# Prologue rebalanced across ACT, DVE and Pool: sink and key-weight preparation, key statistics, query-weight residual, two WG evacuations and first-tile query work moved, with their semaphores

A Trainium2 kernel in raw Bass, reviewed for correctness before it was run.

## The reference

~~~python
import numpy as np
import jax
import jax.numpy as jnp
def _softmax(x, axis=-1):
    return jax.nn.softmax(x, axis=axis)
def _gelu(x):
    return jax.nn.gelu(x, approximate=True)
def _silu(x):
    return jax.nn.silu(x)
def _sigmoid(x):
    return jax.nn.sigmoid(x)
def _layernorm(x, axis=-1, eps=1e-05):
    m = jnp.mean(x, axis=axis, keepdims=True)
    v = jnp.var(x, axis=axis, keepdims=True)
    return (x - m) / jnp.sqrt(v + eps)
def _scatter_add(tgt, idx, src, axis=0):
    return tgt.at[idx].add(src)
def _segment_sum(src, seg, n):
    return jax.ops.segment_sum(src, seg, n)
kernel_name = 'mk_seq_postln_d1_jaxref_r8_a3535d'
def setup_inputs(seed: int=0):
    np.random.seed(seed)
    _w = jnp.asarray
    def _L0_attn_setup():
        import jax, jax.numpy as jnp
        import numpy as np
        H = 16
        D = 128
        M = 16
        ROPE = 64
        THETA = 10000.0
        WIN = 64
        CAP = 50.0
        G = 4
        HID = 256
        QC = 64
        INTER = 256
        def rope_cache(t):
            inv = 1.0 / THETA ** (jnp.arange(0, ROPE, 2, dtype=jnp.float32) / ROPE)
            ang = jnp.arange(t, dtype=jnp.float32)[:, None] * inv[None, :]
            return (jnp.cos(ang), jnp.sin(ang))
        def apply_partial_rope(x, cos, sin):
            x1 = x[..., :ROPE // 2]
            x2 = x[..., ROPE // 2:ROPE]
            rest = x[..., ROPE:]
            return jnp.concatenate([x1 * cos - x2 * sin, x1 * sin + x2 * cos, rest], axis=-1)
        def rmsnorm(x, w, eps=1e-06):
            return x * jax.lax.rsqrt(jnp.mean(x * x, axis=-1, keepdims=True) + eps) * w
        def attend(scores, mask, sink, v, sub):
            b, h, t, _ = scores.shape
            logits = jnp.where(mask, scores, jnp.float32(-1e+30))
            sink_col = jnp.broadcast_to(sink[None, :, None, None], (b, h, t, 1))
            probs = jax.nn.softmax(jnp.concatenate([logits, sink_col], axis=-1), axis=-1)[..., :-1]
            return jnp.einsum(sub, probs, v)
        key = jax.random.key(seed)
        ks = jax.random.split(key, 12)
        s = 0.02
        return {'h': jax.random.normal(ks[0], (2, 256, HID), dtype=jnp.float32), 'Wq_c': jax.random.normal(ks[1], (HID, QC), dtype=jnp.float32) * s, 'Wq_up': jax.random.normal(ks[2], (QC, H * D), dtype=jnp.float32) * s, 'Wk': jax.random.normal(ks[3], (HID, D), dtype=jnp.float32) * s, 'Wv': jax.random.normal(ks[4], (HID, D), dtype=jnp.float32) * s, 'W_comp': jax.random.normal(ks[5], (M * HID, D), dtype=jnp.float32) * s, 'q_norm_w': jnp.ones((D,), dtype=jnp.float32), 'k_norm_w': jnp.ones((D,), dtype=jnp.float32), 'sink': jnp.zeros((H,), dtype=jnp.float32), 'Wg': jax.random.normal(ks[6], (G, H // G * D, INTER), dtype=jnp.float32) * s, 'Wo': jax.random.normal(ks[7], (G * INTER, HID), dtype=jnp.float32) * s}
    _L0_attn_in = _L0_attn_setup()
    def _L0_ffn_setup():
        import jax, jax.numpy as jnp
        import numpy as np
        B, S, D_IN, D_OUT = (4, 256, 256, 256)
        EPS = 1e-10
        key = jax.random.key(seed)
        kx, kw, kb = jax.random.split(key, 3)
        x = jax.random.normal(kx, (B, S, D_IN), dtype=jnp.float32)
        weight = jax.random.normal(kw, (D_OUT, D_IN), dtype=jnp.float32) * 0.02
        bias = jax.random.normal(kb, (D_OUT,), dtype=jnp.float32) * 0.02
        return {'x': x, 'weight': weight, 'bias': bias}
    _L0_ffn_in = _L0_ffn_setup()
    _d = {'L0_attn_h': _L0_attn_in['h'], 'L0_attn_Wq_c': _L0_attn_in['Wq_c'], 'L0_attn_Wq_up': _L0_attn_in['Wq_up'], 'L0_attn_Wk': _L0_attn_in['Wk'], 'L0_attn_Wv': _L0_attn_in['Wv'], 'L0_attn_W_comp': _L0_attn_in['W_comp'], 'L0_attn_q_norm_w': _L0_attn_in['q_norm_w'], 'L0_attn_k_norm_w': _L0_attn_in['k_norm_w'], 'L0_attn_sink': _L0_attn_in['sink'], 'L0_attn_Wg': _L0_attn_in['Wg'], 'L0_attn_Wo': _L0_attn_in['Wo'], 'L0_ffn_weight': _L0_ffn_in['weight'], 'L0_ffn_bias': _L0_ffn_in['bias']}
    _x0 = _d['L0_attn_h']
    _d['L0_attn_h'] = jax.random.normal(jax.random.fold_in(jax.random.key(seed), 1), (2, 1024, 256), dtype=_x0.dtype)
    del _x0
    return _d
def reference(L0_attn_h, L0_attn_Wq_c, L0_attn_Wq_up, L0_attn_Wk, L0_attn_Wv, L0_attn_W_comp, L0_attn_q_norm_w, L0_attn_k_norm_w, L0_attn_sink, L0_attn_Wg, L0_attn_Wo, L0_ffn_weight, L0_ffn_bias):
    def _L0_attn_ref(h, Wq_c, Wq_up, Wk, Wv, W_comp, q_norm_w, k_norm_w, sink, Wg, Wo):
        import jax, jax.numpy as jnp
        import numpy as np
        H = 16
        D = 128
        M = 16
        ROPE = 64
        THETA = 10000.0
        WIN = 64
        CAP = 50.0
        G = 4
        HID = 256
        QC = 64
        INTER = 256
        def rope_cache(t):
            inv = 1.0 / THETA ** (jnp.arange(0, ROPE, 2, dtype=jnp.float32) / ROPE)
            ang = jnp.arange(t, dtype=jnp.float32)[:, None] * inv[None, :]
            return (jnp.cos(ang), jnp.sin(ang))
        def apply_partial_rope(x, cos, sin):
            x1 = x[..., :ROPE // 2]
            x2 = x[..., ROPE // 2:ROPE]
            rest = x[..., ROPE:]
            return jnp.concatenate([x1 * cos - x2 * sin, x1 * sin + x2 * cos, rest], axis=-1)
        def rmsnorm(x, w, eps=1e-06):
            return x * jax.lax.rsqrt(jnp.mean(x * x, axis=-1, keepdims=True) + eps) * w
        def attend(scores, mask, sink, v, sub):
            b, h, t, _ = scores.shape
            logits = jnp.where(mask, scores, jnp.float32(-1e+30))
            sink_col = jnp.broadcast_to(sink[None, :, None, None], (b, h, t, 1))
            probs = jax.nn.softmax(jnp.concatenate([logits, sink_col], axis=-1), axis=-1)[..., :-1]
            return jnp.einsum(sub, probs, v)
        b, t, _ = h.shape
        cos, sin = rope_cache(t)
        q = (h @ Wq_c @ Wq_up).reshape(b, t, H, D).transpose(0, 2, 1, 3)
        q = rmsnorm(apply_partial_rope(q, cos, sin), q_norm_w)
        k_sw = rmsnorm(apply_partial_rope(h @ Wk, cos, sin), k_norm_w)
        v_sw = h @ Wv
        nb = t // M
        ck = rmsnorm(h.reshape(b, nb, M * HID) @ W_comp, k_norm_w)
        scale = 1.0 / jnp.sqrt(jnp.float32(D))
        pos = jnp.arange(t)
        blk_end = jnp.arange(nb) * M + (M - 1)
        valid = blk_end[None, :] < pos[:, None]
        c_scores = jnp.einsum('bhtd,bnd->bhtn', q, ck) * scale
        c_out = attend(c_scores, valid[None, None], sink, ck, 'bhtn,bnd->bhtd')
        sw_scores = jnp.einsum('bhtd,bsd->bhts', q, k_sw) * scale
        sw_scores = CAP * jnp.tanh(sw_scores / CAP)
        sw_mask = (pos[None, :] <= pos[:, None]) & (pos[:, None] - pos[None, :] < WIN)
        sw_out = attend(sw_scores, sw_mask[None, None], sink, v_sw, 'bhts,bsd->bhtd')
        ao = (c_out + sw_out).transpose(0, 2, 1, 3).reshape(b, t, G, H // G * D)
        inter = jnp.einsum('btgf,gfi->btgi', ao, Wg)
        return inter.reshape(b, t, G * INTER) @ Wo
    def _L0_ffn_ref(x, weight, bias):
        import jax, jax.numpy as jnp
        import numpy as np
        B, S, D_IN, D_OUT = (4, 256, 256, 256)
        EPS = 1e-10
        scale = jnp.mean(jnp.abs(weight))
        w_t = jnp.clip(jnp.round(weight / (scale + EPS)), -1.0, 1.0)
        w_ste = weight + jax.lax.stop_gradient(w_t * scale - weight)
        return jnp.einsum('bsi,oi->bso', x, w_ste) + bias
    x = L0_attn_h
    x = _layernorm(x + _L0_attn_ref(x, L0_attn_Wq_c, L0_attn_Wq_up, L0_attn_Wk, L0_attn_Wv, L0_attn_W_comp, L0_attn_q_norm_w, L0_attn_k_norm_w, L0_attn_sink, L0_attn_Wg, L0_attn_Wo), axis=-1)
    x = _layernorm(x + _L0_ffn_ref(x, L0_ffn_weight, L0_ffn_bias), axis=-1)
    return x
_drawn_inputs = setup_inputs
def setup_inputs(seed=0):
    import zlib
    import numpy as np
    out = dict(_drawn_inputs(seed))
    spreads = {'L0_attn_q_norm_w': (1.0, 0.6), 'L0_attn_k_norm_w': (1.0, 0.6), 'L0_attn_sink': (0.0, 2.0)}
    factors = {'L0_attn_Wk': 3.495, 'L0_attn_Wv': 2.779, 'L0_ffn_bias': 2.848}
    for name, (base, spread) in spreads.items():
        noise = np.random.default_rng([zlib.crc32(name.encode()), seed]).standard_normal(out[name].shape)
        drawn = base * np.exp(spread * noise) if base else spread * noise
        out[name] = jnp.asarray(drawn.astype(out[name].dtype))
    for name, factor in factors.items():
        out[name] = (out[name] * factor).astype(out[name].dtype)
    return out
~~~

## The kernel before

This version passed the check below.

Parts that the change does not touch are left out, as marked.

~~~python
from contextlib import ExitStack
import concourse.bass as bass
import numpy as np
from concourse import mybir
BATCH, SEQ, HID = 2, 1024, 256
HEADS, D, QC = 16, 128, 64
BLK, WIN = 16, 64
ROPE = 64
GROUPS, INTER = 4, 256
CAP = 50.0
P = 128
NT = BATCH * SEQ // P
SPREAD = 2.0 ** 3.5
TPB = SEQ // P
NBLK = SEQ // BLK
PAIRS = HEADS // 2
KC = HID // P
VW = D + 1
SPAN = WIN + SEQ
SCALE = float(D) ** -0.5
TAB = 2 * ROPE
MASKED = -1e30
SUB = 8
CHUNKS = BATCH * TPB
# ... lines 25 to 38 left out
def build(nc, h, wqc, wqup, wk, wv, wcomp, qnw, knw, sink, wg, wo, fw, fb, rope_t, block_t, window_t, out):
    f32, bf16, i32 = mybir.dt.float32, mybir.dt.bfloat16, mybir.dt.int32
    f32r, f16 = mybir.dt.float32r, mybir.dt.float16
    ALU, ACT, AX = mybir.AluOpType, mybir.ActivationFunctionType, mybir.AxisListType
# ... lines 43 to 45 left out
    with ctx:
        def sb(name, shape, dt=f32):
            return ctx.enter_context(nc.sbuf_tensor(name, shape, dt))
        def over(name, shape, dt=f32):
            with nc.sbuf_tensor(name, shape, dt) as room:
                return room
        def sem(name):
            return ctx.enter_context(nc.semaphore(name))
        H = sb("H", [P, NT, HID])
# ... lines 55 to 62 left out
        V = sb("V", [P, 2 * NT, VW])
# ... lines 64 to 68 left out
        CW = sb("CW", [P, CHUNKS, HID])
# ... lines 70 to 81 left out
        cw_rows = nc.dram_tensor("cw_rows", (BATCH * NBLK, HEADS * HID), f32).ap()
# ... lines 83 to 91 left out
        K = room_K[:, :].rearrange("p (t d) -> p t d", d=D)
# ... lines 93 to 113 left out
        E = part(room_comp, 0, "p (c a q) -> p c a q", c=2, q=WIN)
# ... lines 115 to 133 left out
        PS = ctx.enter_context(nc.psum_tensor("PS", [P, 8 * 512], f32))
# ... lines 135 to 148 left out
        s_fs, s_fw = sem("s_fs"), sem("s_fw")
        s_tot, s_unit, s_cks, s_ckn, s_small2, s_win, s_fth = (sem(n) for n in (
            "s_tot", "s_unit", "s_cks", "s_ckn", "s_small2", "s_win", "s_fth"))
        s_sm, s_e, s_keep = sem("s_sm"), sem("s_e"), sem("s_keep")
        s_cwa, s_cwd, s_cww, s_cwr = sem("s_cwa"), sem("s_cwd"), sem("s_cww"), sem("s_cwr")
        s_setp, s_sets, s_setd = sem("s_setp"), sem("s_sets"), sem("s_setd")
        s_setn, s_sink, s_below, s_cka = sem("s_setn"), sem("s_sink"), sem("s_below"), sem("s_cka")
        p_q, p_sw, p_cs, p_o, p_pv, p_ct, p_xt, p_f = (sem(n) for n in (
            "p_q", "p_sw", "p_cs", "p_o", "p_pv", "p_ct", "p_xt", "p_f"))
        a_sq, a_tanh, a_es, a_ec, a_qt, a_ct, a_at, a_xt, a_out = (sem(n) for n in (
            "a_sq", "a_tanh", "a_es", "a_ec", "a_qt", "a_ct", "a_at", "a_xt", "a_out"))
        d_nq, d_nl, g_rs = sem("d_nq"), sem("d_nl"), sem("g_rs")
        d_red, d_qn, d_rope, d_add, d_cmax, d_rc, d_ql, d_ao, d_fr, d_y, d_xl, d_x1, d_out, d_al = (sem(n) for n in (
# ... lines 162 to 170 left out
        def ffn_bank(mid):
            return bank(6)[:, 0:HID] if mid else bank(6)[:, HID:2 * HID]
        def wait(eng, s, value):
            if value > 0:
                eng.wait_ge(s, value)
# ... lines 176 to 181 left out
        for n in (0, 2, 4, 6):
            order += [("KV", n), ("KV", n + 1)] + [("H", n + 4 + m) for m in range(2) if n < 4]
        G_H, G_KV = ([order.index((name, n)) for n in range(8)] for name in ("H", "KV"))
        NAMES = ("CK", 1), ("XC", 4), ("KT", 4), ("CKT", 1), ("WG", 8), ("SC", 1), ("FS", 1), ("WE", 8), ("CW", 8), ("FT", 1)
        starts = dict(zip((n for n, _ in NAMES), np.cumsum([16] + [c for _, c in NAMES]).tolist()))
        G_CK, G_XC, G_KT, G_CKT, G_WG, G_SC, G_FS, G_WE, G_CW, G_FT = starts.values()
        by_scalar = [g % 2 == 0 or G_WG <= g < G_WG + 8 if g < G_CW else g - G_CW not in (2, 4, 6) for g in range(G_FT + 1)]
        by_scalar[G_CK], by_scalar[G_SC], by_scalar[G_FS] = True, False, True
        def gbank(g):
            return bank(7 if g == G_FT else 4 + (g - G_XC) % 4 if g >= G_XC else g % 8)
        def ours(mine, start, n):
            return [g for g in range(n) if by_scalar[start + g] != bool(mine)]
        def before_in_bank(g):
            return g - 4 if g >= G_KT else g - 5 if g >= G_XC else g - 8
        def two(g):
            return gbank(g).rearrange("p (k n) -> p k n", k=2)
        def by_head(hf):
# ... lines 199 to 213 left out
        def by_block(g):
            return hB[:, :, :, 16 * g:16 * g + 16].rearrange("p k m n -> p k n m")
        def tokens(part, g):
            return hT[part][:, :, g // 4, (g % 4) * 256:(g % 4) * 256 + 256]
        def value_weights(eng, copy, mine):
# ... lines 219 to 221 left out
        def copied(eng, g):
# ... lines 223 to 231 left out
            for first, n, at in ((G_XC, 4, 0), (G_KT, 5, 4)):
                if first <= g < first + n:
                    eng.wait_ge(s_lo, at + g - first + 1)
                    return
            if G_WE <= g < G_CW:
                eng.wait_ge(s_wl, g - G_WE + 1)
                return
            if G_CW <= g < G_FT:
                eng.wait_ge(s_cwa if by_scalar[g] else s_cwd,
                            sum(by_scalar[x] == by_scalar[g] for x in range(G_CW, g + 1)))
                return
            before = [x for x in range(G_CK, g + 1) if not (G_WE <= x < G_FT or G_XC <= x < G_XC + 4 or G_KT <= x < G_KT + 5)]
            eng.wait_ge(s_eva if by_scalar[g] else s_evd, sum(by_scalar[x] == by_scalar[g] for x in before))
        PARTS = ((0, 0), (1, 0), (0, 1))
        def stored(i):
# ... lines 247 to 252 left out
        def _(sp):
            for g in range(4):
                sp.dma_start(H[:, 4 * g:4 * g + 4, :], h_v[:, 4 * g:4 * g + 4, :]).then_inc(s_h[g], 16)
            sp.dma_start(tables, block_t).then_inc(s_blk, 16)
            sp.dma_start(qw[:, :], qnw.rearrange("(p a) -> p a", a=1)).then_inc(s_small, 16)
            sp.dma_start(kw[:, :], knw.rearrange("(p a) -> p a", a=1)).then_inc(s_small, 16)
            sp.dma_start(sinkb[:, :], sink.partition_broadcast(P)).then_inc(s_small, 16)
            sp.dma_start(wcomp_s[:, :, :], wcomp.rearrange("(m p) d -> p m d", p=P)).then_inc(s_comp, 16)
            for r in range(2):
                sp.dma_start(wqup_s[r * QC:(r + 1) * QC, :], wqup).then_inc(s_wq, 16)
            sp.dma_start(rope_s[:, :, :], rope_t).then_inc(s_tab, 16)
            sp.dma_start(wg_s[:, :, :], wg.rearrange("g (f p) i -> p (g f) i", p=P)).then_inc(s_wg, 16)
            sp.dma_start(wo_s[:, :, :], wo.rearrange("(k p) n -> p k n", p=P)).then_inc(s_wo, 16)
            sp.dma_start(window, window_t).then_inc(s_win, 16)
            sp.dma_start(fw_s[:, :, :], fw.rearrange("(k p) n -> p k n", p=P)).then_inc(s_small2, 16)
            sp.dma_start(fb_s[:, :], fb.partition_broadcast(P)).then_inc(s_small2, 16)
            def queries(t):
                wait(sp, p_cs, 2 * t)
                for n, hf, ready in ((0, 0, a_qt), (0, 1, a_qt), (1, 0, d_ql), (1, 1, d_ql)):
                    heads = slice(8 * hf, 8 * hf + 8)
# ... lines 273 to 275 left out
            def outputs(i):
                wait(sp, p_o, i)
                parts = (0, 0, a_at), (0, 1, a_at), (1, 0, g_al), (1, 1, g_al)
                for n, c, ready in parts if i < NT - 1 else (parts[0], parts[2], parts[1], parts[3]):
# ... lines 280 to 283 left out
                    for r in range(2):
                        sp.dma_start(aoT[:, n, r, :, c * WIN:(c + 1) * WIN],
                                     ao16[r * WIN:(r + 1) * WIN, n, c, :, :].rearrange("p a d -> p (a d)"),
                                     transpose=True).then_inc(s_ah if n == 0 else s_al, 16)
            for i in range(-1, NT + 2):
                if i == 0:
# ... lines 290 to 309 left out
        def _(pe):
# ... lines 311 to 364 left out
            def queries(t):
                for hf in range(2):
                    wait(pe, d_ql, 2 * t + hf - 1)
                    if hf:
                        wait(pe, a_ct, t - 1)
                    for n in (2 * hf, 2 * hf + 1):
                        for w in range(2):
                            last = nc.tensor.matmul(qbank(hf)[:, (n % 2) * 512:(n % 2 + 1) * 512], xcT[:, t * P:(t + 1) * P],
                                                    wqup_p[:, w, n * 512:(n + 1) * 512], start=w == 0, stop=w == 1)
                    last.then_inc(p_q, 1)
            pe.wait_ge(s_up, 2)
            pe.wait_ge(s_lo, 1)
            for g in (9, 10, 11, G_CK):
                copied(pe, g)
            queries(0)
            pe.wait_ge(s_kn, 1)
            for g in range(4):
# ... lines 382 to 389 left out
            for g in range(8):
# ... lines 391 to 395 left out
                end(last)
            pe.wait_ge(s_tot, 8)
            b = begin(G_SC)
            end(nc.tensor.matmul(b[:, 0:8], ones[:, :], total[:, :], start=True, stop=True))
# ... lines 400 to 571 left out
        def _(act):
# ... lines 573 to 575 left out
            def narrow(dst, src, s):
                nc.scalar.activation(dst, src, ACT.Copy).then_inc(s, 1)
            def evac(g, dst, src, scale=1.0):
                act.wait_ge(s_ps, g + 1)
                nc.scalar.mul(dst, src, scale).then_inc(s_eva, 1)
            act.wait_ge(s_wk, 32)
            nc.scalar.activation(wkv[:, 0, :, :], wkv_s[:, :, :], ACT.Copy).then_inc(s_wp, 1)
            act.wait_ge(s_wqc, 16)
            nc.scalar.activation(wqc2[:, 0, :, :, :], wqc_s.unsqueeze(2).to_broadcast([P, KC, 2, QC]), ACT.Copy).then_inc(s_wp, 1)
            def squares(n, data):
                wait(act, s_tot, n)
                room = junk if n else part(room_wgT, 1024, "p a -> p a", TPB * D)
                nc.scalar.activation(room.rearrange("p (a d) -> p a d", d=data.shape[2]), data, ACT.Square,
                                     accum_out=total[:, n:n + 1]).then_inc(s_tot, 1)
            def key_squares(n):
                for g in range(4 * n, 4 * n + 4):
                    copied(act, G_KV[g])
                wait(act, s_tot, n)
                nc.scalar.activation(sqk[:, TPB * n:TPB * (n + 1), :], K[:, TPB * n:TPB * (n + 1), :], ACT.Square).then_inc(s_sq, 1)
            def value_squares(n):
                for g in range(4 * n, 4 * n + 4):
                    copied(act, G_KV[g])
                squares(n, V[:, :, 0:D].rearrange("p (t c) d -> p c t d", c=2)[:, 1, 8 * n:8 * n + 8, :])
            for name, g in order:
                if name == "H":
                    act.wait_ge(s_ps, G_H[g] + 1)
                    nc.scalar.activation(tokens(0, g), two(G_H[g]), ACT.Copy).then_inc(s_hh, 1)
                elif g % 2 == 0:
                    keys_values(act, nc.scalar.copy, s_kva, g)
                if (name, g) == ("H", 5):
                    act.wait_ge(s_sm, 2)
                    nc.scalar.activation(e0[:, :], skm[:, :], ACT.Exp, scale=-1.0).then_inc(s_e, 1)
                    nc.scalar.activation(e1w[:, :], skp[:, :], ACT.Exp).then_inc(s_e, 1)
                    act.wait_ge(s_blk, 16)
                    nc.scalar.activation(level[:, :], tables[:, 0:P], ACT.Copy).then_inc(s_sets, 1)
                if (name, g) == ("H", 7):
                    key_squares(0)
                if (name, g) == ("KV", 4):
                    value_squares(0)
            key_squares(1)
            act.wait_ge(s_wq, 32)
            nc.scalar.activation(wqup_p[:, 0, :], wqup_s[:, :], ACT.Copy).then_inc(s_up, 1)
            value_squares(1)
            def latent(g):
                act.wait_ge(s_ps, G_XC + g + 1)
                nc.scalar.activation(xcT[0:QC, g * 512:(g + 1) * 512], gbank(G_XC + g)[0:QC, :],
                                     ACT.Copy).then_inc(s_hi, 1)
            def square(t, hf):
                act.wait_ge(p_q, 2 * t + hf + 1)
                wait(act, d_red, 2 * t)
                wait(act, p_pv, 2 * t - 3 + hf)
                nc.scalar.activation((sq if t else sq_first)[:, 8 * hf:8 * hf + 8, :], by_head(hf), ACT.Square).then_inc(a_sq, 1)
            evac(G_CK, K[:, NT, :], gbank(G_CK)[:, 0:D])
            nc.scalar.activation(ck_sq, gbank(G_CK)[:, 0:D], ACT.Square, accum_out=ssk[:, NT:]).then_inc(s_cka, 1)
            act.wait_ge(s_wg, 16)
            for g in range(3):
# ... lines 632 to 636 left out
            for g in range(4):
                act.wait_ge(s_ps, G_KT + g + 1)
                nc.scalar.mul(*key_parts(g)[:2], wqk[:, 0:1]).then_inc(s_hi, 1)
            act.wait_ge(s_setd, 1)
            nc.scalar.mul(*key_parts(4)[:2], wqk[:, 0:1]).then_inc(s_hi, 1)
            act.wait_ge(s_ss, 2)
            for g in range(8):
                if g == 1:
                    squares(5, wg_s[:, 12:16, :])
                if g in (3, 5):
                    act.wait_ge(s_wo, 16)
                    squares(6 + g // 4, wo_s[:, 4 * (g // 4):4 * (g // 4) + 4, :])
                evac(G_WG + g, wgT[:, :, 2 * g * P:2 * g * P + 256], two(G_WG + g))
            evac(G_FS, fscale[:, :], gbank(G_FS)[:, 0:1], 1.0 / (HID * HID))
            def query_high(t, hf):
                act.wait_ge(d_qn, 2 * t + hf + 1)
                wait(act, s_qt, 64 * t - 48 + 16 * hf)
                narrow(qp[:, 0, 8 * hf:8 * hf + 8, :], by_head(hf), a_qt)
            def output_weights():
                act.wait_ge(s_unit, 1)
                for g in range(8):
                    act.wait_ge(s_ps, G_WE + g + 1)
                    nc.scalar.mul(Weff[:, 0, 2 * g:2 * g + 2, :], two(G_WE + g), w_unit).then_inc(s_wh, 1)
                    if g in (4, 5):
                        act.wait_ge(s_ps, G_CKT + 1)
                        query_high(0, g - 4)
            def step(i, front, mid, proj, ffn):
                def feed_forward_high():
                    act.wait_ge(p_xt, i - 1)
                    narrow(x1T[:, 0, :, :], x1_bank(mid).rearrange("p (k n) -> p k n", k=KC), a_xt)
                def results(tile):
                    act.wait_ge(g_sh, tile + 1)
                    act.wait_ge(s_out, 16 * tile + 16)
                    nc.scalar.activation(res[:, :], zs[tile % 2], ACT.Identity, bias=shift[:, 0:1],
                                         scale=ny[:, HEADS + 1:HEADS + 2]).then_inc(a_out, 1)
                if front and i > 0:
                    square(i + 1, 1)
# ... lines 674 to 730 left out
        def _(dve):
            V_ = nc.vector
# ... lines 733 to 762 left out
            def rsqrt(*rooms):
                for n in range(10):
                    rsqrt_part(n, *rooms)
                after_link()
            def evac(g, dst, src, scale=None):
                dve.wait_ge(s_ps, g + 1)
                if scale is None:
                    V_.tensor_copy(dst, src).then_inc(s_evd, 1)
                else:
                    V_.tensor_scalar(dst, src, scale, None, ALU.mult).then_inc(s_evd, 1)
            V_.memset(ones[:, :], 1.0).then_inc(s_id, 1)
            windows = V[:, :, :].rearrange("p (b w) d -> p b w d", b=BATCH)
# ... lines 775 to 777 left out
            dve.wait_ge(s_wp, 1)
            V_.tensor_tensor(wkv[:, 1, :, :], wkv_s[:, :, :], wkv[:, 0, :, :].bitcast(f32), ALU.subtract).then_inc(s_wr, 1)
            dve.wait_ge(s_wp, 2)
            V_.tensor_tensor(wqc2[:, 1, :, :, :], wqc_s.unsqueeze(2).to_broadcast([P, KC, 2, QC]), wqc2[:, 0, :, :, :].bitcast(f32),
                             ALU.subtract).then_inc(s_wr, 1)
            def key_sums(n):
                dve.wait_ge(s_sq, n + 1)
                V_.tensor_reduce(ssk[:, TPB * n:TPB * (n + 1)], sqk[:, TPB * n:TPB * (n + 1), :], AX.X, ALU.add).then_inc(s_ss, 1)
            for name, g in order:
                if name == "H":
                    dve.wait_ge(s_hh, g + 1)
                    V_.tensor_tensor(tokens(1, g), two(G_H[g]), tokens(0, g).bitcast(f32), ALU.subtract).then_inc(s_hl, 1)
                elif g % 2:
                    keys_values(dve, V_.tensor_copy, s_kvd, g)
                if (name, g) == ("H", 3):
                    dve.wait_ge(s_small, 48)
                    V_.scalar_tensor_tensor(wqk[:, :], qw[:, :], SPREAD ** -0.5, kw[:, :], ALU.mult, ALU.mult).then_inc(s_sm, 1)
                    link(V_.tensor_scalar(skm[:, :], sinkb[:, :], 0.0, None, ALU.max))
                    V_.tensor_tensor(skp[:, :], sinkb[:, :], skm[:, :], ALU.subtract).then_inc(s_sm, 1)
                if (name, g) == ("KV", 5):
                    key_sums(0)
            for g in range(6, 8):
                copied(dve, G_KV[g])
            dve.wait_ge(s_tab, 16)
            for bt in range(BATCH):
                t = slice(bt * TPB, bt * TPB + TPB)
                chained(V_.tensor_tensor(krt1[:, t, :], K[:, t, 0:ROPE], rope_s[:, :, 0:ROPE], ALU.mult))
            key_sums(1)
            dve.wait_ge(s_ss, 2)
            link(V_.tensor_scalar(nx[:, 0:NT], ssk[:, 0:NT], 1.0 / D, 1e-6, ALU.mult, ALU.add))
            rsqrt(*(v[:, 0:NT] for v in (nx, ny, nu, nt)))
            dve.wait_ge(s_kr, 1)
            link(V_.tensor_tensor(K[:, 0:NT, 0:ROPE], krt1[:, :, :], krt2[:, :, :], ALU.add))
            def latent_low(g):
                dve.wait_ge(s_hi, g + 1)
                V_.tensor_tensor(xcT[QC:P, g * 512:(g + 1) * 512], gbank(G_XC + g)[0:QC, :],
                                 xcT[0:QC, g * 512:(g + 1) * 512].bitcast(f32), ALU.subtract).then_inc(s_lo, 1)
            V_.tensor_tensor(K[:, 0:NT, :], K[:, 0:NT, :], ny[:, 0:NT].unsqueeze(2).to_broadcast([P, NT, D]),
                             ALU.mult).then_inc(s_kn, 1)
            dve.wait_ge(s_cka, 1)
            V_.tensor_scalar(ckw[:, :], ssk[:, NT:], 1.0 / D, 1e-6, ALU.mult, ALU.add).then_inc(s_cks, 1)
            latent_low(0)
            dve.wait_ge(s_ckn, 1)
            copied(dve, G_CK)
            V_.tensor_scalar(K[:, NT, :], K[:, NT, :], ckn[:, 0:1], None, ALU.mult).then_inc(s_kn, 1)
            for g in range(1, 4):
                latent_low(g)
            dve.wait_ge(s_kn, 1)
            V_.memset(ny[:, :], 1.0).then_inc(s_out, 16)
            V_.memset(nu[:, :], -0.5).then_inc(s_setn, 1)
            link(V_.memset(nx[:, :], 1.0))
            dve.wait_ge(s_small2, 32)
            V_.tensor_reduce(fsum[:, :], fw_s[:, :, :], AX.XY, ALU.add, apply_absolute_value=True).then_inc(s_fs, 1)
            for g in range(4):
                dve.wait_ge(s_hi, 5 + g)
                hi, src, lo = key_parts(g)
                V_.scalar_tensor_tensor(lo, src, wqk[:, 0:1], hi, ALU.mult, ALU.subtract).then_inc(s_lo, 1)
            dve.wait_ge(s_ps, G_CKT + 1)
            hi, src, lo = key_parts(4)
            link(V_.tensor_scalar(ckTv[:, 0, :], src, kw[:, 0:1], None, ALU.mult))
            V_.scalar_tensor_tensor(ckTv[:, 1, :], src, kw[:, 0:1], ckTv[:, 0, :], ALU.mult, ALU.subtract).then_inc(s_setd, 1)
            dve.wait_ge(s_hi, 9)
            V_.scalar_tensor_tensor(lo, src, wqk[:, 0:1], hi, ALU.mult, ALU.subtract).then_inc(s_lo, 1)
            def query_sums(t):
                for hf in range(2):
                    dve.wait_ge(a_sq, 2 * t + hf + 1)
                    V_.tensor_reduce(ssq[:, 8 * hf:8 * hf + 8], (sq if t else sq_first)[:, 8 * hf:8 * hf + 8, :], AX.X, ALU.add).then_inc(d_red, 1)
                dve.wait_ge(d_red, 2 * t + 2)
                V_.tensor_scalar(nx[:, 0:HEADS], ssq[:, :], SPREAD / D, SPREAD * 1e-6, ALU.mult, ALU.add).then_inc(d_nq, 1)
            def rope_products(t, hf):
                heads = slice(8 * hf, 8 * hf + 8)
                q_rope = by_head(hf)[:, :, 0:ROPE]
                tab = rope_s[:, t % TPB:t % TPB + 1, :]
                V_.tensor_tensor(rt2[:, heads, :], q_rope, tab[:, :, ROPE:].to_broadcast([P, 8, ROPE]), ALU.mult)
                V_.tensor_tensor(q_rope, q_rope, tab[:, :, 0:ROPE].to_broadcast([P, 8, ROPE]), ALU.mult).then_inc(d_rope, 1)
            def rope_sums(t):
                for hf in range(2):
                    heads = slice(8 * hf, 8 * hf + 8)
# ... lines 856 to 862 left out
                dve.wait_ge(g_rs, t + 1)
                dve.wait_ge(d_add, 2 * t + hf + 1)
                V_.tensor_tensor(by_head(hf), by_head(hf),
                                 ny[:, heads].unsqueeze(2).to_broadcast([P, 8, D]), ALU.mult).then_inc(d_qn, 1)
            query_sums(0)
            for hf in range(2):
                rope_products(0, hf)
            rope_sums(0)
            dve.wait_ge(s_ps, G_SC + 1)
            V_.tensor_copy(total[:, :], gbank(G_SC)[:, 0:8]).then_inc(s_evd, 1)
            copied(dve, G_SC)
            for n, (a, b) in enumerate(((0, 2), (2, 6), (6, 8))):
                last = V_.tensor_reduce(norms[:, n:n + 1], total[:, a:b], AX.X, ALU.add)
            link(last)
# ... lines 877 to 884 left out
            link(V_.reciprocal(unit[:, 0:2], unit[:, 2:4]))
            V_.tensor_tensor(o_inv[:, :], v_inv, w_inv, ALU.mult).then_inc(s_unit, 1)
            def factors():
                dve.wait_ge(s_e, 2)
                for par in range(2):
                    rows = slice(par * 64, par * 64 + 64)
                    V_.tensor_scalar(e1[rows, :], e1w[rows, :].rearrange("p (a r) -> p r a", r=2)[:, par, :], unit[rows, 2:3], None,
                                     ALU.mult)
                V_.tensor_scalar(V[:, :, D], V[:, :, D], v_inv, None, ALU.mult).then_inc(s_unit, 1)
            def weights_rest(*groups):
                for g in groups:
                    dve.wait_ge(s_wh, g + 1)
                    V_.scalar_tensor_tensor(Weff[:, 1, 2 * g:2 * g + 2, :], two(G_WE + g), w_unit,
                                            Weff[:, 0, 2 * g:2 * g + 2, :], ALU.mult, ALU.subtract).then_inc(s_wl, 1)
            NORM1, NORM2 = HEADS, HEADS + 1
            def step(i, front, mid, proj, ffn):
# ... lines 901 to 904 left out
                if ffn:
                    dve.wait_ge(a_xt, i - 1)
                    V_.tensor_tensor(x1T[:, 1, :, :], x1_bank(mid).rearrange("p (k n) -> p k n", k=KC),
                                     x1T[:, 0, :, :], ALU.subtract).then_inc(d_xl, 1)
                def row_max(hf):
                    dve.wait_ge(p_cs, 2 * i + hf + 1)
                    wait(dve, a_ec, 2 * i)
                    V_.tensor_reduce(mn[:, 8 * hf:8 * hf + 8], scores(i)[:, hf, :, :], AX.X, ALU.max,
                                     negate=True).then_inc(d_cmax, 1)
# ... lines 914 to 920 left out
                if ffn:
                    dve.wait_ge(p_f, i - 1)
                    dve.wait_ge(g_xb, i - 1)
                    wait(dve, a_out, i - 3)
                    V_.scalar_tensor_tensor(zs[i % 2], ffn_bank(mid), fscale[:, 0:1], x1b, ALU.mult,
                                            ALU.add).then_inc(d_fr, 1)
                    dve.wait_ge(d_fr, i - 1)
                    chained(V_.bn_stats(bns[:, 1, :], zs[i % 2]))
                if front and mid:
                    rope_sums(t)
                if front:
                    for hf in range(2):
                        if first:
                            weights_rest(hf)
                        query_norms(t, hf)
                if first:
                    weights_rest(2, 3)
                def divide(c):
                    dve.wait_ge(p_pv, 2 * i + c + 1)
                    full = bank(4, 4).rearrange("p (k x) -> p k x", x=1024)[:, :, 0:3 * VW].rearrange("p k (n d) -> p k n d", d=VW)
                    third = bank(5)[:, 0:2 * VW].rearrange("p (n d) -> p n d", d=VW)
                    def split(x):
                        return x[:, 0:6].rearrange("p (k n) -> p k n", k=2), x[:, 6:8]
                    for pv, d, e in zip((full[:, :, :, D], third[:, :, D]), split(dn), split(e1)):
                        chained(V_.tensor_tensor(d, pv, e, ALU.add))
                    if c == 0:
                        dve.wait_ge(a_ec, 2 * i + 2)
                        wait(dve, g_cn, i)
                        V_.reciprocal(rc[:, :], sc[:, :]).then_inc(d_rc, 1)
                    after_link()
                    link(V_.reciprocal(r8[:, :], dn[:, :]))
                    wait(dve, g_al, 2 * i + c - 1)
                    for o, pv, r in ((ao[:, c, 0:6, :].rearrange("p (k n) d -> p k n d", k=2), full[:, :, :, 0:D],
                                      split(r8)[0].unsqueeze(3).to_broadcast([P, 2, 3, D])),
# ... lines 955 to 958 left out
                def query_rest(hf):
                    heads = slice(8 * hf, 8 * hf + 8)
                    dve.wait_ge(a_qt, 2 * i + 3 + hf)
                    wait(dve, s_qt, 64 * i + 48 + 16 * hf)
                    V_.tensor_tensor(qp[:, 1, heads, :], by_head(hf), qp[:, 0, heads, :], ALU.subtract).then_inc(d_ql, 1)
                if mid:
                    divide(0)
                if front:
                    query_rest(0)
                    query_rest(1)
                    if first:
                        weights_rest(4, 5, 6, 7)
                        query_sums(1)
                def norms_of(sets):
                    after_link()
                    if sets.stop == 2:
                        wait(dve, a_out, i - 2)
                    for n in range(sets.start, sets.stop):
                        chained(V_.bn_aggr(mv[:, n, :], bns[:, n, :]))
                    after_link()
                    V_.tensor_scalar(nx[:, HEADS + sets.start:HEADS + sets.stop], mv[:, sets, 1], 1e-5, None,
                                     ALU.add).then_inc(d_nl, 1)
                if ffn and not mid:
                    norms_of(slice(1, 2))
                if proj:
                    dve.wait_ge(p_o, i)
                    wait(dve, g_x1, i - 1)
                    V_.scalar_tensor_tensor(y[:, :], bank(7)[:, 0:HID], o_inv[:, 0:1], H[:, i - 1, :], ALU.mult,
                                            ALU.add).then_inc(d_y, 1)
                    dve.wait_ge(d_y, i)
                    chained(V_.bn_stats(bns[:, 0, :], y[:, :]))
# ... lines 990 to 1005 left out
                if i == NT - 1:
                    dve.wait_ge(a_at, 2 * NT)
                    dve.wait_ge(s_al, 64 * i)
                    V_.tensor_tensor(ao16[:, 1, 1, :, :], ao[:, 1, :, :], ao16[:, 0, 1, :, :], ALU.subtract).then_inc(d_al, 1)
            all_steps(step)
        @block_ctx.gpsimd
        def _(pool):
            G = nc.gpsimd
# ... lines 1014 to 1020 left out
            for g in range(8):
                pool.wait_ge(s_hl, g + 1)
                G.tensor_tensor(by_block(g), *(tokens(n, g).bitcast(f32).rearrange("p k (n m) -> p k n m", m=BLK) for n in range(2)),
                                ALU.add).then_inc(s_hp, 1)
            G.memset(half[:, :], -0.5).then_inc(s_setp, 1)
            pool.wait_ge(s_small, 48)
            left = sinkb
            for n in range(2):
                G.tensor_copy(skh[:, n, :], left[:, :]).then_inc(s_sink, 1)
                pool.wait_ge(s_sink, 2 * n + 1)
                G.tensor_tensor(skr[:, n, :], left[:, :], skh[:, n, :], ALU.subtract).then_inc(s_sink, 1)
                pool.wait_ge(s_sink, 2 * n + 2)
                left = skr[:, n, :]
            for g in range(6, 8):
                copied(pool, G_KV[g])
            pool.wait_ge(s_tab, 16)
            for bt in range(BATCH):
                t = slice(bt * TPB, bt * TPB + TPB)
                G.tensor_tensor(krt2[:, t, 0:32], K[:, t, 32:64], rope_s[:, :, 96:128], ALU.mult)
                last = G.tensor_tensor(krt2[:, t, 32:64], K[:, t, 0:32], rope_s[:, :, 64:96], ALU.mult)
            last.then_inc(s_kr, 1)
            pool.wait_ge(s_up, 1)
            G.tensor_tensor(wqup_p[:, 1, :], wqup_s[:, :], wqup_p[:, 0, :].bitcast(f32), ALU.subtract).then_inc(s_up, 1)
            pool.wait_ge(s_cks, 1)
            pool.wait_ge(s_setp, 3)
            G.tensor_tensor(ckn[:, :], ckw[:, :], half[:, :], ALU.pow).then_inc(s_ckn, 1)
            pool.wait_ge(s_ps, G_XC + 4)
            G.tensor_copy(below, tables[:, P:].unsqueeze(1).to_broadcast([P, HEADS, NBLK])).then_inc(s_below, 1)
            pool.wait_ge(s_below, 1)
            for n, left in enumerate((sinkb, skr[:, 0, :], skr[:, 1, :])):
                row = slice(32 * n + 32, 32 * n + 33)
                G.tensor_copy(below[row, :, NBLK - 1], left[row, :]).then_inc(s_below, 1)
                pool.wait_ge(s_below, n + 2)
            def local_tables():
                pool.wait_ge(s_tot, 8)
                pool.wait_ge(s_win, 16)
                pool.wait_ge(s_e, 1)
                G.tensor_tensor(keep[:, :, :], window.unsqueeze(1).to_broadcast([P, HEADS, WIN]),
                                e0[:, :].unsqueeze(2).to_broadcast([P, HEADS, WIN]), ALU.mult).then_inc(s_keep, 1)
                copied(pool, G_FS)
                G.tensor_scalar(fthr[:, :], fscale[:, :], 1e-10, 0.5, ALU.add, ALU.mult).then_inc(s_fth, 1)
                pool.wait_ge(s_fth, 1)
                G.tensor_scalar(fthn[:, :], fthr[:, :], -1.0, None, ALU.mult).then_inc(s_fth, 1)
                G.tensor_scalar(fw_a[:, :, :], fw_s[:, :, :], fthr[:, 0:1], 1.0, ALU.is_gt, ALU.mult)
                pool.wait_ge(s_fth, 2)
                G.tensor_scalar(fw_b[:, :, :], fw_s[:, :, :], fthn[:, 0:1], 1.0, ALU.is_lt, ALU.mult).then_inc(s_fth, 1)
                pool.wait_ge(s_fth, 3)
                G.tensor_tensor(ternary[:, :, :], fw_a[:, :, :], fw_b[:, :, :], ALU.subtract).then_inc(s_fw, 1)
            def step(i, front, mid, proj, ffn):
                t = i + 1
                def output_low(c):
                    pool.wait_ge(a_at, 2 * i + c + 1)
                    wait(pool, s_al, 64 * i)
                    G.tensor_tensor(ao16[:, 1, c, :, :], ao[:, c, :, :], ao16[:, 0, c, :, :], ALU.subtract).then_inc(g_al, 1)
                def mask(c):
                    if i == c == 0:
                        pool.wait_ge(s_keep, 1)
                    pool.wait_ge(a_es, 2 * i + c + 1)
                    if c == 0 and front:
                        pool.wait_ge(d_red, 2 * t + 2)
                    wait(pool, p_pv, 2 * i + c - 1)
                    G.tensor_tensor(Pm[:, c, :, :], E[:, c, :, :], keep[:, :, :], ALU.mult).then_inc(g_mask, 1)
                if i == -1:
                    pool.wait_ge(s_setn, 1)
                if front:
                    pool.wait_ge(d_nq, t + 1)
                    G.tensor_tensor(ny[:, 0:HEADS], nx[:, 0:HEADS], nu[:, 0:HEADS], ALU.pow).then_inc(g_rs, 1)
                if i == -1:
                    local_tables()
                if mid:
                    mask(0)
                if mid:
                    mask(1)
                    pool.wait_ge(d_rc, i + 1)
                    wait(pool, p_ct, i)
                    n = SUB * groups(i) - 1
                    G.tensor_tensor(Ec[:, 0:n, :], Ec[:, 0:n, :], rc[:, :].unsqueeze(1).to_broadcast([P, n, HEADS]),
                                    ALU.mult).then_inc(g_cn, 1)
                    output_low(0)
                def roots(first, last, done):
                    pool.wait_ge(d_nl, done)
                    both = slice(HEADS + first, HEADS + last)
# ... lines 1103 to 1107 left out
                def biased():
                    wait(pool, d_fr, i - 1)
                    G.tensor_tensor(x1b, x1[:, :], fb_s[:, :], ALU.add).then_inc(g_xb, 1)
                if proj and mid:
                    roots(0, 2 if ffn else 1, i)
                    if ffn:
                        shifted()
                    wait(pool, p_xt, i - 1)
                    G.tensor_scalar(x1[:, :], y[:, :], mv[:, 0, 0:1], ny[:, HEADS:HEADS + 1], ALU.subtract,
                                    ALU.mult).then_inc(g_x1, 1)
# ... lines 1118 to 1130 left out
_INS = ["L0_attn_h", "L0_attn_Wq_c", "L0_attn_Wq_up", "L0_attn_Wk", "L0_attn_Wv", "L0_attn_W_comp",
        "L0_attn_q_norm_w", "L0_attn_k_norm_w", "L0_attn_sink", "L0_attn_Wg", "L0_attn_Wo",
        "L0_ffn_weight", "L0_ffn_bias"]
def kernel(**inputs):
# ... lines 1135 to 1142 left out
    args = [nc.dram_tensor(n, a.shape, _mybir.dt.from_np(a.dtype), kind="ExternalInput").ap()
            for n, a in arrays.items()]
    out = nc.dram_tensor("out", (BATCH, SEQ, HID), _mybir.dt.float32, kind="ExternalOutput").ap()
# ... lines 1146 to 1148 left out
~~~

## The change

The change shortens the prologue by taking work out of the busy ACT and DVE transpose loops and starting the first query projection earlier. The sink clamp goes to Pool. The low part of `wqup_p` goes to DVE under `s_upl`, and the product `wqk` moves later on DVE under `s_wqk`. `latent_low` calls run earlier, two of the eight WG evacuations move from ACT to DVE, and `rope_sums(0)` joins the first step, interleaved with `weights_rest`. With `value_squares` now after the loop, all the squares share one scratch, `junk`.

~~~diff
--- before.py
+++ after.py
@@ -151,9 +151,10 @@
             "s_tot", "s_unit", "s_cks", "s_ckn", "s_small2", "s_win", "s_fth"))
         s_sm, s_e, s_keep = sem("s_sm"), sem("s_e"), sem("s_keep")
         s_cwa, s_cwd, s_cww, s_cwr = sem("s_cwa"), sem("s_cwd"), sem("s_cww"), sem("s_cwr")
         s_setp, s_sets, s_setd = sem("s_setp"), sem("s_sets"), sem("s_setd")
-        s_setn, s_sink, s_below, s_cka = sem("s_setn"), sem("s_sink"), sem("s_below"), sem("s_cka")
+        s_setn, s_sink, s_below, s_cka, s_upl = sem("s_setn"), sem("s_sink"), sem("s_below"), sem("s_cka"), sem("s_upl")
+        s_wqk = sem("s_wqk")
         p_q, p_sw, p_cs, p_o, p_pv, p_ct, p_xt, p_f = (sem(n) for n in (
             "p_q", "p_sw", "p_cs", "p_o", "p_pv", "p_ct", "p_xt", "p_f"))
         a_sq, a_tanh, a_es, a_ec, a_qt, a_ct, a_at, a_xt, a_out = (sem(n) for n in (
             "a_sq", "a_tanh", "a_es", "a_ec", "a_qt", "a_ct", "a_at", "a_xt", "a_out"))
@@ -184,9 +185,9 @@
         G_H, G_KV = ([order.index((name, n)) for n in range(8)] for name in ("H", "KV"))
         NAMES = ("CK", 1), ("XC", 4), ("KT", 4), ("CKT", 1), ("WG", 8), ("SC", 1), ("FS", 1), ("WE", 8), ("CW", 8), ("FT", 1)
         starts = dict(zip((n for n, _ in NAMES), np.cumsum([16] + [c for _, c in NAMES]).tolist()))
         G_CK, G_XC, G_KT, G_CKT, G_WG, G_SC, G_FS, G_WE, G_CW, G_FT = starts.values()
-        by_scalar = [g % 2 == 0 or G_WG <= g < G_WG + 8 if g < G_CW else g - G_CW not in (2, 4, 6) for g in range(G_FT + 1)]
+        by_scalar = [g % 2 == 0 or G_WG <= g < G_WG + 8 and g - G_WG not in (5, 7) if g < G_CW else g - G_CW not in (2, 4, 6) for g in range(G_FT + 1)]
         by_scalar[G_CK], by_scalar[G_SC], by_scalar[G_FS] = True, False, True
         def gbank(g):
             return bank(7 if g == G_FT else 4 + (g - G_XC) % 4 if g >= G_XC else g % 8)
         def ours(mine, start, n):
@@ -257,11 +258,11 @@
             sp.dma_start(qw[:, :], qnw.rearrange("(p a) -> p a", a=1)).then_inc(s_small, 16)
             sp.dma_start(kw[:, :], knw.rearrange("(p a) -> p a", a=1)).then_inc(s_small, 16)
             sp.dma_start(sinkb[:, :], sink.partition_broadcast(P)).then_inc(s_small, 16)
             sp.dma_start(wcomp_s[:, :, :], wcomp.rearrange("(m p) d -> p m d", p=P)).then_inc(s_comp, 16)
+            sp.dma_start(rope_s[:, :, :], rope_t).then_inc(s_tab, 16)
             for r in range(2):
                 sp.dma_start(wqup_s[r * QC:(r + 1) * QC, :], wqup).then_inc(s_wq, 16)
-            sp.dma_start(rope_s[:, :, :], rope_t).then_inc(s_tab, 16)
             sp.dma_start(wg_s[:, :, :], wg.rearrange("g (f p) i -> p (g f) i", p=P)).then_inc(s_wg, 16)
             sp.dma_start(wo_s[:, :, :], wo.rearrange("(k p) n -> p k n", p=P)).then_inc(s_wo, 16)
             sp.dma_start(window, window_t).then_inc(s_win, 16)
             sp.dma_start(fw_s[:, :, :], fw.rearrange("(k p) n -> p k n", p=P)).then_inc(s_small2, 16)
@@ -371,9 +372,9 @@
                         for w in range(2):
                             last = nc.tensor.matmul(qbank(hf)[:, (n % 2) * 512:(n % 2 + 1) * 512], xcT[:, t * P:(t + 1) * P],
                                                     wqup_p[:, w, n * 512:(n + 1) * 512], start=w == 0, stop=w == 1)
                     last.then_inc(p_q, 1)
-            pe.wait_ge(s_up, 2)
+            pe.wait_ge(s_upl, 1)
             pe.wait_ge(s_lo, 1)
             for g in (9, 10, 11, G_CK):
                 copied(pe, g)
             queries(0)
@@ -583,15 +584,13 @@
             act.wait_ge(s_wqc, 16)
             nc.scalar.activation(wqc2[:, 0, :, :, :], wqc_s.unsqueeze(2).to_broadcast([P, KC, 2, QC]), ACT.Copy).then_inc(s_wp, 1)
             def squares(n, data):
                 wait(act, s_tot, n)
-                room = junk if n else part(room_wgT, 1024, "p a -> p a", TPB * D)
-                nc.scalar.activation(room.rearrange("p (a d) -> p a d", d=data.shape[2]), data, ACT.Square,
+                nc.scalar.activation(junk.rearrange("p (a d) -> p a d", d=data.shape[2]), data, ACT.Square,
                                      accum_out=total[:, n:n + 1]).then_inc(s_tot, 1)
             def key_squares(n):
                 for g in range(4 * n, 4 * n + 4):
                     copied(act, G_KV[g])
-                wait(act, s_tot, n)
                 nc.scalar.activation(sqk[:, TPB * n:TPB * (n + 1), :], K[:, TPB * n:TPB * (n + 1), :], ACT.Square).then_inc(s_sq, 1)
             def value_squares(n):
                 for g in range(4 * n, 4 * n + 4):
                     copied(act, G_KV[g])
@@ -601,22 +600,19 @@
                     act.wait_ge(s_ps, G_H[g] + 1)
                     nc.scalar.activation(tokens(0, g), two(G_H[g]), ACT.Copy).then_inc(s_hh, 1)
                 elif g % 2 == 0:
                     keys_values(act, nc.scalar.copy, s_kva, g)
-                if (name, g) == ("H", 5):
-                    act.wait_ge(s_sm, 2)
-                    nc.scalar.activation(e0[:, :], skm[:, :], ACT.Exp, scale=-1.0).then_inc(s_e, 1)
-                    nc.scalar.activation(e1w[:, :], skp[:, :], ACT.Exp).then_inc(s_e, 1)
-                    act.wait_ge(s_blk, 16)
-                    nc.scalar.activation(level[:, :], tables[:, 0:P], ACT.Copy).then_inc(s_sets, 1)
-                if (name, g) == ("H", 7):
-                    key_squares(0)
-                if (name, g) == ("KV", 4):
-                    value_squares(0)
+            key_squares(0)
             key_squares(1)
             act.wait_ge(s_wq, 32)
             nc.scalar.activation(wqup_p[:, 0, :], wqup_s[:, :], ACT.Copy).then_inc(s_up, 1)
+            value_squares(0)
             value_squares(1)
+            act.wait_ge(s_sm, 2)
+            nc.scalar.activation(e0[:, :], skm[:, :], ACT.Exp, scale=-1.0).then_inc(s_e, 1)
+            nc.scalar.activation(e1w[:, :], skp[:, :], ACT.Exp).then_inc(s_e, 1)
+            act.wait_ge(s_blk, 16)
+            nc.scalar.activation(level[:, :], tables[:, 0:P], ACT.Copy).then_inc(s_sets, 1)
             def latent(g):
                 act.wait_ge(s_ps, G_XC + g + 1)
                 nc.scalar.activation(xcT[0:QC, g * 512:(g + 1) * 512], gbank(G_XC + g)[0:QC, :],
                                      ACT.Copy).then_inc(s_hi, 1)
@@ -645,9 +641,10 @@
                     squares(5, wg_s[:, 12:16, :])
                 if g in (3, 5):
                     act.wait_ge(s_wo, 16)
                     squares(6 + g // 4, wo_s[:, 4 * (g // 4):4 * (g // 4) + 4, :])
-                evac(G_WG + g, wgT[:, :, 2 * g * P:2 * g * P + 256], two(G_WG + g))
+                if by_scalar[G_WG + g]:
+                    evac(G_WG + g, wgT[:, :, 2 * g * P:2 * g * P + 256], two(G_WG + g))
             evac(G_FS, fscale[:, :], gbank(G_FS)[:, 0:1], 1.0 / (HID * HID))
             def query_high(t, hf):
                 act.wait_ge(d_qn, 2 * t + hf + 1)
                 wait(act, s_qt, 64 * t - 48 + 16 * hf)
@@ -788,41 +785,39 @@
                     dve.wait_ge(s_hh, g + 1)
                     V_.tensor_tensor(tokens(1, g), two(G_H[g]), tokens(0, g).bitcast(f32), ALU.subtract).then_inc(s_hl, 1)
                 elif g % 2:
                     keys_values(dve, V_.tensor_copy, s_kvd, g)
-                if (name, g) == ("H", 3):
-                    dve.wait_ge(s_small, 48)
-                    V_.scalar_tensor_tensor(wqk[:, :], qw[:, :], SPREAD ** -0.5, kw[:, :], ALU.mult, ALU.mult).then_inc(s_sm, 1)
-                    link(V_.tensor_scalar(skm[:, :], sinkb[:, :], 0.0, None, ALU.max))
-                    V_.tensor_tensor(skp[:, :], sinkb[:, :], skm[:, :], ALU.subtract).then_inc(s_sm, 1)
-                if (name, g) == ("KV", 5):
-                    key_sums(0)
             for g in range(6, 8):
                 copied(dve, G_KV[g])
+            key_sums(0)
             dve.wait_ge(s_tab, 16)
             for bt in range(BATCH):
                 t = slice(bt * TPB, bt * TPB + TPB)
                 chained(V_.tensor_tensor(krt1[:, t, :], K[:, t, 0:ROPE], rope_s[:, :, 0:ROPE], ALU.mult))
             key_sums(1)
             dve.wait_ge(s_ss, 2)
             link(V_.tensor_scalar(nx[:, 0:NT], ssk[:, 0:NT], 1.0 / D, 1e-6, ALU.mult, ALU.add))
             rsqrt(*(v[:, 0:NT] for v in (nx, ny, nu, nt)))
-            dve.wait_ge(s_kr, 1)
-            link(V_.tensor_tensor(K[:, 0:NT, 0:ROPE], krt1[:, :, :], krt2[:, :, :], ALU.add))
+            dve.wait_ge(s_up, 1)
+            V_.tensor_tensor(wqup_p[:, 1, :], wqup_s[:, :], wqup_p[:, 0, :].bitcast(f32), ALU.subtract).then_inc(s_upl, 1)
             def latent_low(g):
                 dve.wait_ge(s_hi, g + 1)
                 V_.tensor_tensor(xcT[QC:P, g * 512:(g + 1) * 512], gbank(G_XC + g)[0:QC, :],
                                  xcT[0:QC, g * 512:(g + 1) * 512].bitcast(f32), ALU.subtract).then_inc(s_lo, 1)
+            latent_low(0)
+            dve.wait_ge(s_kr, 1)
+            link(V_.tensor_tensor(K[:, 0:NT, 0:ROPE], krt1[:, :, :], krt2[:, :, :], ALU.add))
             V_.tensor_tensor(K[:, 0:NT, :], K[:, 0:NT, :], ny[:, 0:NT].unsqueeze(2).to_broadcast([P, NT, D]),
                              ALU.mult).then_inc(s_kn, 1)
             dve.wait_ge(s_cka, 1)
             V_.tensor_scalar(ckw[:, :], ssk[:, NT:], 1.0 / D, 1e-6, ALU.mult, ALU.add).then_inc(s_cks, 1)
-            latent_low(0)
+            for g in range(1, 4):
+                latent_low(g)
             dve.wait_ge(s_ckn, 1)
             copied(dve, G_CK)
             V_.tensor_scalar(K[:, NT, :], K[:, NT, :], ckn[:, 0:1], None, ALU.mult).then_inc(s_kn, 1)
-            for g in range(1, 4):
-                latent_low(g)
+            dve.wait_ge(s_small, 48)
+            V_.scalar_tensor_tensor(wqk[:, :], qw[:, :], SPREAD ** -0.5, kw[:, :], ALU.mult, ALU.mult).then_inc(s_wqk, 1)
             dve.wait_ge(s_kn, 1)
             V_.memset(ny[:, :], 1.0).then_inc(s_out, 16)
             V_.memset(nu[:, :], -0.5).then_inc(s_setn, 1)
             link(V_.memset(nx[:, :], 1.0))
@@ -865,10 +860,11 @@
                 V_.tensor_tensor(by_head(hf), by_head(hf),
                                  ny[:, heads].unsqueeze(2).to_broadcast([P, 8, D]), ALU.mult).then_inc(d_qn, 1)
             query_sums(0)
             for hf in range(2):
+                g = 2 * hf + 5
+                evac(G_WG + g, wgT[:, :, 2 * g * P:2 * g * P + 256], two(G_WG + g))
                 rope_products(0, hf)
-            rope_sums(0)
             dve.wait_ge(s_ps, G_SC + 1)
             V_.tensor_copy(total[:, :], gbank(G_SC)[:, 0:8]).then_inc(s_evd, 1)
             copied(dve, G_SC)
             for n, (a, b) in enumerate(((0, 2), (2, 6), (6, 8))):
@@ -925,17 +921,19 @@
                     V_.scalar_tensor_tensor(zs[i % 2], ffn_bank(mid), fscale[:, 0:1], x1b, ALU.mult,
                                             ALU.add).then_inc(d_fr, 1)
                     dve.wait_ge(d_fr, i - 1)
                     chained(V_.bn_stats(bns[:, 1, :], zs[i % 2]))
-                if front and mid:
+                if first:
+                    weights_rest(0)
+                if front:
                     rope_sums(t)
                 if front:
                     for hf in range(2):
                         if first:
-                            weights_rest(hf)
+                            weights_rest(1 + hf)
                         query_norms(t, hf)
                 if first:
-                    weights_rest(2, 3)
+                    weights_rest(3)
                 def divide(c):
                     dve.wait_ge(p_pv, 2 * i + c + 1)
                     full = bank(4, 4).rearrange("p (k x) -> p k x", x=1024)[:, :, 0:3 * VW].rearrange("p k (n d) -> p k n d", d=VW)
                     third = bank(5)[:, 0:2 * VW].rearrange("p (n d) -> p n d", d=VW)
@@ -964,11 +962,13 @@
                 if mid:
                     divide(0)
                 if front:
                     query_rest(0)
+                    if first:
+                        weights_rest(4)
                     query_rest(1)
                     if first:
-                        weights_rest(4, 5, 6, 7)
+                        weights_rest(5, 6, 7)
                         query_sums(1)
                 def norms_of(sets):
                     after_link()
                     if sets.stop == 2:
@@ -1023,8 +1023,12 @@
                 G.tensor_tensor(by_block(g), *(tokens(n, g).bitcast(f32).rearrange("p k (n m) -> p k n m", m=BLK) for n in range(2)),
                                 ALU.add).then_inc(s_hp, 1)
             G.memset(half[:, :], -0.5).then_inc(s_setp, 1)
             pool.wait_ge(s_small, 48)
+            G.tensor_scalar(skm[:, :], sinkb[:, :], 0.0, None, ALU.max).then_inc(s_sm, 1)
+            pool.wait_ge(s_sm, 1)
+            G.tensor_tensor(skp[:, :], sinkb[:, :], skm[:, :], ALU.subtract).then_inc(s_sm, 1)
+            pool.wait_ge(s_sm, 2)
             left = sinkb
             for n in range(2):
                 G.tensor_copy(skh[:, n, :], left[:, :]).then_inc(s_sink, 1)
                 pool.wait_ge(s_sink, 2 * n + 1)
@@ -1038,10 +1042,8 @@
                 t = slice(bt * TPB, bt * TPB + TPB)
                 G.tensor_tensor(krt2[:, t, 0:32], K[:, t, 32:64], rope_s[:, :, 96:128], ALU.mult)
                 last = G.tensor_tensor(krt2[:, t, 32:64], K[:, t, 0:32], rope_s[:, :, 64:96], ALU.mult)
             last.then_inc(s_kr, 1)
-            pool.wait_ge(s_up, 1)
-            G.tensor_tensor(wqup_p[:, 1, :], wqup_s[:, :], wqup_p[:, 0, :].bitcast(f32), ALU.subtract).then_inc(s_up, 1)
             pool.wait_ge(s_cks, 1)
             pool.wait_ge(s_setp, 3)
             G.tensor_tensor(ckn[:, :], ckw[:, :], half[:, :], ALU.pow).then_inc(s_ckn, 1)
             pool.wait_ge(s_ps, G_XC + 4)
@@ -1081,8 +1083,9 @@
                     wait(pool, p_pv, 2 * i + c - 1)
                     G.tensor_tensor(Pm[:, c, :, :], E[:, c, :, :], keep[:, :, :], ALU.mult).then_inc(g_mask, 1)
                 if i == -1:
                     pool.wait_ge(s_setn, 1)
+                    pool.wait_ge(s_unit, 1)
                 if front:
                     pool.wait_ge(d_nq, t + 1)
                     G.tensor_tensor(ny[:, 0:HEADS], nx[:, 0:HEADS], nu[:, 0:HEADS], ALU.pow).then_inc(g_rs, 1)
                 if i == -1:
~~~

## The check

The check is the build for the chip, then a run in the instruction-level simulator with its race detector on. The run must end, and the outputs must be finite and agree with the reference within bounds. The ways it can end:

A. it passes
B. a data race: two accesses to the same memory (SBUF, PSUM or DRAM) that nothing orders, a PSUM bank conflict among them
C. a semaphore race: a wait that different increments can meet, or an increment or clear that is not ordered with a wait and can change what the wait sees
D. deadlock or hang: instructions wait on each other for ever, whether the build finds the cycle, the simulator stops, or the run times out
E. NaN or inf turns up in an output or on the way
F. wrong values: finite, but they differ from the reference by more than the check allows
G. a read of memory that was never written or still holds another tile's data, or an access out of bounds
H. the build refuses the kernel: no space, an operand or instruction that the hardware rules do not allow, or a check of the builder such as low-precision accumulation
I. the chip stops the program with an error

## The review, before the run

**`wqk`: the place with the least trust.**
- Before, DVE wrote `wqk` with `.then_inc(s_sm, 1)` and `skp` supplied the second increment. ACT's `act.wait_ge(s_sm, 2)` ahead of the exponentials therefore also covered `wqk`.
- Now both `s_sm` increments come from Pool (`skm`, `skp`). DVE writes `wqk` with `.then_inc(s_wqk, 1)`. The diff creates and increments `s_wqk`, but no wait on it is added, and unchanged lines cannot name a new semaphore.
- ACT reads `wqk[:, 0:1]` in `nc.scalar.mul(*key_parts(g)[:2], wqk[:, 0:1])` for g = 0..3, after only `act.wait_ge(s_ps, G_KT + g + 1)`.

**Indirect ordering for `wqk`.**
- PE starts the KT groups after `pe.wait_ge(s_kn, 1)`, and each bank needs `copied` of XC group g, which is `s_lo >= g + 1`.
- DVE's order is: K times `ny` (`s_kn` = 1), `ckw`, `latent_low(1..3)` (`s_lo` = 4), the wait for `s_ckn`, `K[:, NT, :]` (`s_kn` = 2), and only then `wqk`. Every signal KT can depend on precedes the write. Even `s_kn` = 2 would not cover it.
- `s_lo` = 5 comes after `wqk` but itself needs ACT's first key multiply (`s_hi` 5), so it cannot order that multiply.
- ACT's `square(0, hf)` depends on `p_q`, which needs `s_upl` and `s_lo` 1, both earlier.
- The fifth key multiply is safe, because `s_setd` follows `wqk` on DVE. The first four are unordered against the write.
- In time they may be close. After `s_kn` 1, DVE still has three 512-column subtractions, a Pool round trip and the CK scaling to do. An early ACT read would also see unwritten scales.

**WG evacuation counts: safe.**
- The starts are CK 16, XC 17, KT 21, CKT 25, WG 26, SC 34, FS 35, WE 36, CW 44, FT 52.
- Groups 31 and 33 become DVE's. `s_evd` is 1, 2, then 3 for SC. `s_eva` is CK 1, WG 0–4 → 6, WG 6 → 7, FS 8, FT 9. `copied` derives the same numbers from `by_scalar`.
- FS reuses the bank of 31 and WE+1 that of 33; both now wait on DVE. DVE writes `wgT` after its own `key_sums`, with `s_ss` at 2.

**Scratch: safe.**
- `squares(0)` runs after `key_squares(1)`, so it has passed the same KV waits as the old first user of `junk`. `squares(1)` waits for `s_tot` 1.
- The removed wait in `key_squares` appears to have guarded the old `room_wgT` scratch, which is no longer written there.

**`wqup_p`: safe.** DVE waits `s_up` 1 for the high half and PE waits `s_upl` 1. The visible wait for `s_up` 2 was replaced. An overlay in omitted lines is a small doubt.

**Sink: safe.** Pool waits on `s_sm` 1 between `skm` and `skp`, and ACT waits for 2. `s_e` still guards `e0` and `e1w`.

**Latent: safe.** `latent_low(0)` needs `s_hi` 1, which does not depend on `s_kn`. The `s_lo` numbering is unchanged: 4 latents, then 5 keys. CK's second PSUM read precedes `latent(0)` in ACT order, so PE's reuse of that bank follows it.

**First step, deadlock: none found.**
- Pool's new `s_unit` wait is met before DVE enters the step, and `rope_sums(0)` is now inside it.
- `weights_rest(0)` needs `s_wh` 1, after `s_unit`.
- ACT needs `d_qn` 1 after WE 4, and PE's WE 4 needs `s_wl` 1, already given. `query_rest(1)` needs `a_qt` 2, hence WE 5 and `s_wl` 2, also given.

**Numerics and build.** The arithmetic is the same on another engine. Pool touches only SBUF in the moved operations, and shapes are unchanged.

Chances: A 7%, B 81%, C 2%, D 3%, E 3%, F 1%, G 2%, H 1%, I 0%.

Forecast: B

## The result

The version read memory that it had not written, or went out of bounds.

~~~text
RuntimeError: Attempt to read data for sbuf tensor wqk (id: 33) accessed memory that's uninitialized
~~~

## The repair

A later version passed the same check. Against the failing version:

~~~diff
--- before.py
+++ after.py
@@ -624,18 +624,19 @@
             evac(G_CK, K[:, NT, :], gbank(G_CK)[:, 0:D])
             nc.scalar.activation(ck_sq, gbank(G_CK)[:, 0:D], ACT.Square, accum_out=ssk[:, NT:]).then_inc(s_cka, 1)
             act.wait_ge(s_wg, 16)
             for g in range(3):
                 squares(2 + g, wg_s[:, 4 * g:4 * g + 4, :])
                 latent(g)
             latent(3)
             square(0, 0)
             square(0, 1)
+            act.wait_ge(s_wqk, 1)
             for g in range(4):
                 act.wait_ge(s_ps, G_KT + g + 1)
                 nc.scalar.mul(*key_parts(g)[:2], wqk[:, 0:1]).then_inc(s_hi, 1)
             act.wait_ge(s_setd, 1)
             nc.scalar.mul(*key_parts(4)[:2], wqk[:, 0:1]).then_inc(s_hi, 1)
             act.wait_ge(s_ss, 2)
             for g in range(8):
                 if g == 1:
                     squares(5, wg_s[:, 12:16, :])
~~~

## Why

**The fault.** ACT reads `wqk` with nothing that makes it wait for the write. The reading line is `nc.scalar.mul(*key_parts(g)[:2], wqk[:, 0:1]).then_inc(s_hi, 1)` for g = 0..3. The wait just before it is `act.wait_ge(s_ps, G_KT + g + 1)`, which speaks of PSUM and not of `wqk`.

**How the guard was lost.** Before the change, DVE wrote `wqk` inside the transpose loop with `.then_inc(s_sm, 1)`, and `skp` gave the second increment. ACT passed `act.wait_ge(s_sm, 2)` before its exponentials, far ahead of the key multiplies, so that wait covered `wqk` too.

In the changed version both `s_sm` increments come from Pool, for `skm` and `skp`. The `wqk` product moved late on DVE and now increments `s_wqk`. The change creates `s_wqk` and increments it, but adds no wait on it. ACT still waits for `s_sm` 2, which no longer says anything about `wqk`.

**Order of events.** On DVE the sequence is:
1. K times `ny`, which gives `s_kn` 1.
2. `ckw`, which gives `s_cks`.
3. `latent_low(1)` to `latent_low(3)`.
4. The wait for Pool's `s_ckn`, and for the CK evacuation.
5. The scaling of `K[:, NT, :]`, which gives `s_kn` 2.
6. The wait for `s_small`, and only then `wqk`.

PE waits for `s_kn` 1 after `queries(0)`. With G_XC = 17 and G_KT = 21, `before_in_bank(21)` is 17, and `copied` asks `s_lo >= 1` for that group. `latent_low(0)` already gave this before `s_kn` 1. If the omitted PE lines use these helpers as their names suggest, the first key group can finish at step 2 or 3.

ACT, once past `square(0, 1)`, can then multiply while DVE is still several instructions short of step 6. The printed code writes `wqk` only there, so an early read finds memory that was never written. That is the message: "sbuf tensor wqk (id: 33) accessed memory that's uninitialized".

The other visible readers are covered. ACT's fifth multiply waits for `s_setd`, which DVE raises after `wqk`, and DVE's own uses stand behind `link(V_.memset(nx[:, :], 1.0))`, where DVE waits for an increment on an instruction of its own that is later than the write.

**The repair.** The whole repair is one added line, `act.wait_ge(s_wqk, 1)`, ahead of the g loop. `s_wqk` has one increment, attached to the instruction that writes `wqk`, so the wait releases only when the product is complete. One wait covers all the later ACT reads. This cures the missing order and does not merely silence the check.

It closes no cycle. The last things DVE needs from ACT before `wqk` are `s_hi` up to 4, `s_cka` and the CK evacuation, all of which ACT has issued before the new wait. It does not need `s_hi` 5.

**Not settled.** The message names the tensor but not the instruction, engine or trip. That the first key multiply is the reader follows from the code and from the one-line repair.

## On a chip

Yes: the engines run independently, as the Trainium skill says in "Trainium Architecture — The Big Picture", and no semaphore orders these two, so ACT could scale keys by whatever bytes SBUF held. No chip run is shown. DVE later forms the low part as the product minus that high part, which may absorb some of the error, so its size in the output is not known.

## The review in hindsight

The review found the cause: it named `wqk` as the least trusted place, saw that no wait on `s_wqk` was added, and showed that every signal the first four key multiplies can depend on precedes the write. It then chose another letter, giving B 81% and G 2%.

The step left open is "In time they may be close." It was left as a guess, and the consequence, "An early ACT read would also see unwritten scales", was noted but given almost no weight.

Two things in the code pointed to G. The printed code writes `wqk` only once, so a read that comes first can find no older value, only unwritten memory. And the review itself listed what DVE does after `s_kn` 1: three 512-column subtractions, a Pool round trip and the CK scaling. `before_in_bank(21)` = 17 asks only `s_lo` 1, already given, which leaves room for the read to come first.

## What to carry to other kernels

When a producer moves to a new semaphore, list every consumer that the old semaphore covered, including those that relied on an earlier wait in their own engine's order, and find a wait for each. A semaphore that is created and incremented but never waited on is a reason to look for a lost order. To judge how a missing wait shows first, ask whether the buffer held any value before the write: for a buffer written once, in space that nothing else uses, an early read is a read of unwritten memory.
